# A change to a kernel

A Trainium2 kernel in raw Bass. Each change is traced through the code before it is run; then its result is given, and at the end why.

## The inputs

From the reference program:

~~~python
kernel_name = 'mk_prb_d1_jaxref_r8_047af4'
~~~

The reference program's inputs, by name, type and shape:

~~~text
L0_attn_x: float32 [2, 1024, 128]
L0_attn_qkv_w: float32 [384, 128]
L0_attn_qkv_b: float32 [384]
L0_attn_out_w: float32 [128, 128]
L0_attn_out_b: float32 [128]
L0_ffn_ew: float32 [6, 3]
L0_ffn_act_w: float32 [6]
L0_ffn_We: float32 [20, 128, 128]
L0_ffn_be: float32 [20, 128]
L0_ffn_Wq: float32 [6, 128, 128]
L0_ffn_Wk: float32 [6, 128, 128]
L0_ffn_Wv: float32 [6, 128, 128]
L0_ffn_Wo: float32 [6, 128, 128]
L0_ffn_ln_g: float32 [128]
L0_ffn_ln_b: float32 [128]
~~~

## The kernel

This version passes the check below. Parts that the changes do not touch are left out, as marked.

~~~python
import concourse.bass as bass
from concourse import mybir
from contextlib import ExitStack
F32 = mybir.dt.float32
BF16 = mybir.dt.bfloat16
ACT = mybir.ActivationFunctionType
ALU = mybir.AluOpType
AX = mybir.AxisListType
D = 128
NB, S = 2, 1024
T = NB * S
TT = T // 128
TB = S // 128
CH = 512
NCH = S // CH
HA, DA = 16, 8
HB, DB = 8, 16
NODES, PREV = 6, 5
UP = 8
RING = 4
STAGES = 4
KROW = 96
MROW = KROW
KALL = KROW + 3
STRIP = 32
GQ = 256
VW = 32
LROW = 16
SCALE_A, SCALE_B = DA ** -0.5, DB ** -0.5
EPS_A, EPS_B = 1e-5, 1e-6
MASKED = -1e30
Q_ROWS = [(0, 3, 1), (3, 6, 2), (4, 5, 1)]
K_ROWS = [(2, 5, 1), (1, 6, 4), (0, 1, 1)]
def edges():
    first, out = 0, []
    for c in range(NODES):
        n = min(c + 1, PREV)
        out.append(((first + n - 1, first, first + n // 2), (c, c - n + 1, c - n + 1 + n // 2)))
        first += n
    return out
KEY_TILES = {"A": [[0], [1, 7], [2, 6], [3, 5], [4]], "B": [[j] for j in range(TB)]}
N_TILES = {kind: len(KEY_TILES[kind]) for kind in "AB"}
N_PROBS = {"A": 5, "B": 4}
MT_SLOT = {"A": 1, "B": 3}
def key_tiles(kind, i):
    out, at = [], 0
    for j in KEY_TILES[kind][i]:
        q0 = 128 * j if kind == "A" else 0
        out.append((j, at, q0))
        at += S - q0
    return out
def query_tiles(kind, i):
    if kind == "B":
        return [(i, 0, S)]
    return [(TB - 1 - j, at, at + S - q0) for j, at, q0 in key_tiles(kind, i)]
def width(kind, i):
    return query_tiles(kind, i)[-1][2]
def pieces(kind, i):
    return [(lo, min(lo + CH, width(kind, i))) for lo in range(0, width(kind, i), CH)]
def strip_blocks(kind, g):
    return [g, TB - 1 - g] if kind == "A" else [2 * g, 2 * g + 1]
def block_column(kind, t):
    g = next(g for g in range(S // GQ) if t in strip_blocks(kind, g))
    return g * GQ + strip_blocks(kind, g).index(t) * 128
def last_tile(kind, g):
    return [j for tiles in KEY_TILES[kind] for j in tiles if kind == "B" or j <= max(strip_blocks(kind, g))][-1]
N_PIECES = {k: sum(len(pieces(k, j)) for j in range(N_TILES[k])) for k in "AB"}
NODE_AT = {(4, 4): ("node", 0), (4, 6): ("node", 1)}
PREP_AT = {(1, 1): ("k", 0), (1, 5): ("k", 1), (5, 1): ("q", 0), (5, 5): ("q", 1),
           (6, 1): ("v", 0), (6, 5): ("v", 1)}
PREP_A_AT = {(2, 2): ("k", 0), (3, 2): ("k", 1), (4, 2): ("q", 0), (5, 2): ("q", 1),
             (6, 2): ("v", 0), (6, 4): ("v", 1)}
XA_AT = {(1, 1): ("xa", 0), (1, 5): ("xa", 1), (2, 1): ("xa", 2), (2, 5): ("xa", 3)}
FIN_AT = {(4, 4): ("lnode", 0), (4, 6): ("lnode", 1), (5, 1): ("fin", 0), (5, 5): ("fin", 1)}
TAIL_AT = {(0, 2): ("direct", 0), (0, 4): ("skip", 0), (0, 6): ("skip", 1), (1, 2): ("direct", 1),
           (1, 4): ("contexts", 0), (1, 5): ("contexts", 1), (1, 6): ("turned", 0), (1, 7): ("turned", 1)}
N_LATE = 3
WO = D + 1
START_AT = {(0, 0): ("bias", 1), (0, 1): ("bias", 2), (0, 2): ("bias", 3),
            (0, 4): ("rot", 8), (1, 2): ("rot", 9), (1, 4): ("rot", 10), (2, 2): ("rot", 11),
            (2, 4): ("rot", 12), (3, 2): ("rot", 13), (3, 4): ("rot", 14), (4, 2): ("rot", 15),
            (4, 4): ("va", 2), (5, 2): ("va", 3)}
KINDS = ["A0", "AL", "AZ", "B0", "BL", "BE", "T"]
TIMES = {"A0": 1, "AL": NB * HA // UP - 2, "AZ": 1, "B0": 1, "BL": (NODES - 1) * NB, "BE": 1, "T": 1}
EXTRA = {"A0": START_AT, "AL": {}, "AZ": PREP_A_AT, "B0": PREP_AT, "BL": {**NODE_AT, **PREP_AT},
         "BE": {**XA_AT, **FIN_AT}, "T": {}}
PREPARES = ("AZ", "B0", "BL")
CUT_AT = {**{k: {} for k in ("A0", "AL", "BE", "T")}, "AZ": {3: [0], 4: [1], 5: [2], 6: [3]},
          "B0": {1: [0], 2: [1], 5: [2], 6: [3]}, "BL": {1: [0], 2: [1], 5: [2], 6: [3]}}
READ_AT = {"B0": {2: [0], 3: [1]}, "BL": {2: [0]}, "BE": {2: [0]}}
SPREAD_AT = {"B0": 4, "BL": 3, "BE": 3, "T": 0}
NORM_AT = {"B0": 7, "BL": 4, "BE": 4}
STEPS = {k: 3 if k == "T" else UP for k in KINDS}
TURNS = {k: N_TILES["A"] if k[0] == "A" else TB for k in KINDS}
def step_at(kind, which, turn):
    if which is None:
        return None
    turns = [0, 2, 3, 5, 6] if which == "A" and kind[0] != "A" else list(range(N_TILES[which]))
    return turns.index(turn) if turn in turns else None
def which_turns(kind):
    return "A" if kind[0] == "A" else "B"
def kind_at(kind, k, lag):
    if k - lag >= 0:
        return None if kind == "T" else kind[0]
    return {"A0": None, "AL": "A", "AZ": "A", "B0": "A", "BL": "B", "BE": "B", "T": "B"}[kind]
class Count:
    def __init__(self, **per):
        self.per = {k: per.get(k, 0) for k in KINDS}
    def before(self, kind, r):
        n = sum(self.per[x] * TIMES[x] for x in KINDS[:KINDS.index(kind)])
        return n + r * self.per[kind] if TIMES[kind] > 1 and self.per[kind] else n
    def after(self, kind, r):
        return self.before(kind, r) + self.per[kind]
def pieces_before(kind, k):
    return sum(N_PIECES[kind_at(kind, u, 2)] for u in range(k) if kind_at(kind, u, 2))
def steps_before(kind, k, lag):
    return sum(N_TILES[kind_at(kind, u, lag)] for u in range(k) if kind_at(kind, u, lag))
PHASES = Count(A0=1, AL=1, AZ=1, B0=1, BL=1, BE=1)
PIECES = Count(**{k: pieces_before(k, STEPS[k]) for k in KINDS})
MAXIMA = Count(**{k: steps_before(k, UP, 0) for k in KINDS if k != "T"})
ADDED = Count(**{k: steps_before(k, STEPS[k], 2) for k in KINDS})
PREPS = Count(AZ=1, B0=1, BL=1)
PREP_STEPS = Count(**{k: len(EXTRA[k]) for k in ("AZ", "B0", "BL")})
NODE_PHASES = Count(BL=1)
NORMS = Count(B0=NB, BL=1, BE=1, T=1)
CUR_COPIES = Count(BL=4)
CUR_FIRST = 2
FINISH = [(0, TB), (TB, TB // 2), (TB + TB // 2, TB // 2)]
N_CONST = 12 + 2 * RING
def added(kind, r, k):
    if k < -3:
        return ADDED.before(kind, r) - (N_TILES[kind_at(kind, 0, 3)] if kind_at(kind, 0, 3) else 0)
    return ADDED.before(kind, r) + steps_before(kind, k + 3, 2)
def piece_no(kind, k, j):
    which = kind_at(kind, k, 2)
    return pieces_before(kind, k) + sum(len(pieces(which, t)) for t in range(j))
def prep_no(kind, what, w):
    return [v for _, v in sorted(EXTRA[kind].items())].index((what, w)) + 1
def dual_attention_kernel(nc, x, w_qk, w_va, w_oa, b_a, out_b, cos, sin, ew, act_w, we_t, we_q,
                          be, wq, wk, wv, wo, ln_g, ln_b, out):
    ctx = ExitStack()
    with ctx:
        def sb(name, shape, dt=F32):
            return ctx.enter_context(nc.sbuf_tensor(name, shape, dt))
        def pb(name, shape, dt=F32):
            return ctx.enter_context(nc.psum_tensor(name, shape, dt))
        def sem(name):
            return ctx.enter_context(nc.semaphore(name))
        qk_dram = {"A": nc.dram_tensor("dram_qk_a", (2, 6, NB * HA * DA, S), BF16).ap(),
                   "B": nc.dram_tensor("dram_qk_b", (2, 6, NB * HB * DB, S), BF16).ap()}
        raw_dram = {"A": nc.dram_tensor("dram_raw_a", (NB * HA, 128, GQ), F32).ap(),
                    "B": nc.dram_tensor("dram_raw_b", (NB * HB, 128, GQ), F32).ap()}
        rec_dram = {"A": nc.dram_tensor("dram_rec_a", (NB, HA, S), F32).ap(),
                    "B": nc.dram_tensor("dram_rec_b", (NB, HB, S), F32).ap()}
# ... lines 155 to 188 left out
        ewb = sb("ewb", [128, NODES * 3])
        actb = sb("actb", [128, NODES])
        be_sb = sb("be_sb", [128, NODES * 3])
        vbias = sb("vbias", [128, NODES * 3])
        row_o = sb("row_o", [1, 128])
        rec_h = sb("rec_h", [128, TB])
        lng = sb("lng", [128, D])
        lnb = sb("lnb", [128, D])
        stats = sb("stats", [128, TT * 6])
        mv = sb("mv", [128, TT * 2])
        rstd = sb("rstd", [128, TT])
        power = sb("power", [128, TT])
        zeros = sb("zeros", [128, CH])
        fin = sb("fin", [128, T])
# ... lines 203 to 210 left out
        cps = pb("cps", [128, CH])
        misc = pb("misc", [128, CH])
        sems = ("wqk_in wa_in wb_in dve_const pool_const ln_stats ln_pow xn_ready xt_ps xt_sb dve_order rot_ps rot_done "
                "rope_full rope_hi rope_res rope_mid a_low va_ps va_sb comp_ps comp_sb wo_ready bias_ps bias_used x_ready "
                "cur_ready s1_ready max_done max_parts "
                "mt_ready mrow_sb s2_ready exp_done pv_done ctx_sb vs_ready prep_ps prep_full parts_done v_ready "
                "node_ready vsrc_in sums_in ctx_in rec_ready rec_out rec_in ctx_ready last_ctx lnode_ps lnode_sb spread_zero spread_in dir_ps dir_used base_ps base_sb base_t xa_ps xa_done fin_ps fin_sb "
                "fin_stats fin_pow out_ready stored")
        (wqk_in, wa_in, wb_in, dve_const, pool_const, ln_stats, ln_pow, xn_ready, xt_ps, xt_sb, dve_order, rot_ps, rot_done,
         rope_full, rope_hi, rope_res, rope_mid, a_low, va_ps, va_sb, comp_ps, comp_sb, wo_ready, bias_ps,
         bias_used, x_ready, cur_ready, s1_ready, max_done,
         max_parts, mt_ready, mrow_sb, s2_ready, exp_done, pv_done, ctx_sb, vs_ready, prep_ps, prep_full,
         parts_done, v_ready, node_ready, vsrc_in, sums_in, ctx_in, rec_ready, rec_out, rec_in, ctx_ready, last_ctx, lnode_ps, lnode_sb, spread_zero, spread_in,
         dir_ps, dir_used, base_ps, base_sb, base_t, xa_ps,
         xa_done, fin_ps, fin_sb, fin_stats, fin_pow, out_ready, stored) = [sem(n) for n in sems.split()]
        x_in = [sem(f"x_in{n}") for n in range(NB)]
        qk_in = [sem(f"qk_in{n}") for n in range(RING)]
        mrow_in = [sem(f"mrow_in{n}") for n in range(RING)]
        ctx_out = [sem(f"ctx_out{n}") for n in range(2)]
        written = sem("written")
        a_written = [sem(f"a_written{n}") for n in range(STAGES)]
# ... lines 232 to 237 left out
        misc_rows = misc[0:3 * TB, 0:64].bitcast(BF16)
        def need(eng, s, value):
            if isinstance(value, int) and value <= 0:
                return
            eng.wait_ge(s, value)
        def walk(phase):
            phase("A0", 0, 0, 0)
            for r in range(TIMES["AL"]):
                phase("AL", r, 0, 0)
            phase("AZ", 0, 0, 0)
            phase("B0", 0, 0, 1)
            for c in range(1, NODES):
                for b in range(NB):
                    phase("BL", (c - 1) * NB + b, c, b)
            phase("BE", 0, 0, 0)
            phase("T", 0, 0, 1)
        def head_row(kind, r, k, b):
            if kind[0] == "A" or kind == "B0" and k < 0:
                return {"A0": 0, "AL": r * UP + UP, "AZ": 3 * UP, "B0": 4 * UP}[kind] + k
            here = {"B0": 0, "BL": b * -1 + 1, "BE": 1, "T": 0}[kind]
            other = {"B0": 1, "BL": b, "BE": 0, "T": 1}[kind]
            return here * HB + k if 0 <= k < UP else other * HB + k % UP
        block = ctx.enter_context(nc.Block())
        @block.sync
        def _(sp):
            xt = x.rearrange("(t p) d -> p t d", p=128)
            def load_x(h):
                sp.dma_start(xtok[:, h * S:(h + 1) * S].rearrange("p (t d) -> p t d", d=D),
                             xt[:, h * TB:(h + 1) * TB, :]).then_inc(x_in[h], 16)
# ... lines 267 to 286 left out
            def write_parts(which, n, rows, op, w, done, parts_ready, only=(0, 1, 2)):
                for part in only:
                    lo, hi, step = (Q_ROWS, K_ROWS)[op][part]
                    groups = len(range(lo, hi, step))
                    sp.wait_ge(*parts_ready[part])
                    sp.dma_start(qk_dram[which][op, lo:hi:step, rows, w * CH:(w + 1) * CH
                                                ].rearrange("r p s -> p r s"),
                                 parts[n % STAGES][:, part:part + 1, :].broadcast_to([128, groups, CH])
                                 ).then_inc(done, 16)
            def write_a(n, only=(0, 1, 2)):
                b, w, op = n // (2 * NCH), n // 2 % NCH, n % 2
                write_parts("A", n, slice(b * 128, (b + 1) * 128), op, w, a_written[n % STAGES],
                            [(rope_hi, n + 1), (rope_mid, n + 1), (a_low, n + 1)], only)
# ... lines 300 to 307 left out
            def load_unit(kind, r, k, b):
                which = "B" if kind[0] == "B" or (kind, k) == ("AZ", UP) else "A"
                row = 0 if (kind, k) == ("AZ", UP) else head_row(kind, r, k, b)
                dims, slot = (DA, DB)[which == "B"], k % RING
                if k < UP:
                    need(sp, pv_done, added(kind, r, k - RING))
                else:
                    need(sp, written, 4 * 3 * 16 * PREPS.after(kind, r))
                for op, dst in ((0, qs[slot]), (1, ks[slot])):
                    sp.dma_start(dst[0:6 * dims, :],
                                 qk_dram[which][op, :, bass.ds(row * dims, dims), :]
                                 ).then_inc(qk_in[slot], 16)
# ... lines 320 to 322 left out
            def store(n):
                t0, tiles = FINISH[n]
                sp.wait_ge(out_ready, n + 1)
                sp.dma_start(out.rearrange("(t p) d -> p t d", p=128)[:, t0:t0 + tiles, :],
                             fin[:, t0 * D:(t0 + tiles) * D].rearrange("p (t d) -> p t d", d=D)).then_inc(stored, 16)
            def norm_batches(kind, b):
                return {"B0": [0, 1], "BL": [b], "BE": [0], "T": [1]}.get(kind, [])
            def normed(kind):
                which, heads, width = ("A", HA, DA) if kind == "B0" else ("B", HB, DB)
                return which, heads, heads - N_LATE * (kind == "T"), width
            def read_before(kind, r, b, which_of, what):
                which, heads, some, width = normed(kind)
                cols = heads * S // 128
                for n in which_of:
                    batch = norm_batches(kind, b)[n]
                    raw = raw_dram[which][bass.ds(batch * heads, some), :, :]
                    if what == "sums":
                        sp.dma_start(sums[0:some * S // cols, n * cols:(n + 1) * cols],
                                     raw[:, LROW:128:VW, :].rearrange("h g (a n) -> h g a n", n=cols)
                                     ).then_inc(sums_in, 16)
                        continue
                    dst = ctx_a[:, n * S:(n + 1) * S] if which == "A" else ctx_b
                    for g in range(S // GQ):
                        sp.dma_start(dst[0:some * width, g * GQ:(g + 1) * GQ], raw[:, g * VW:g * VW + width, :]
                                     ).then_inc(ctx_in, 16)
            def spread_reciprocals(kind, r, b):
                which, heads, some, width = normed(kind)
                cols = heads * S // 128
                sp.wait_ge(rec_ready, NORMS.after(kind, r))
                for n, batch in enumerate(norm_batches(kind, b)):
                    sp.dma_start(rec_dram[which][bass.ds(batch, 1), 0:some, :].rearrange("o h (a n) -> (o h a) n", n=cols),
                                 sums[0:some * S // cols, n * cols:(n + 1) * cols]).then_inc(rec_out, 16)
            def read_reciprocals(kind, r, b):
                which, heads, some, width = normed(kind)
                sp.wait_ge(rec_out, 16 * NORMS.after(kind, r))
                for n, batch in enumerate(norm_batches(kind, b)):
                    dst = table[:, n * S:(n + 1) * S] if which == "A" else rec_b[0:some * width, :]
                    src = rec_dram[which][bass.ds(batch, 1), 0:some, :].rearrange("o h n -> (o h) n")
                    sp.dma_start(dst, src.unsqueeze(1).broadcast_to([some, width, S])).then_inc(rec_in, 16)
            def phase(kind, r, c, b):
                ph = PHASES.before(kind, r)
                for k in range(STEPS[kind]):
# ... lines 365 to 377 left out
                        for s in ctx_out if k == min(READ_AT[kind]) else ():
                            sp.wait_ge(s, 16 * (UP // 2) * ph)
                        sp.wait_ge(prep_ps, PREP_STEPS.before(kind, r))
                        read_before(kind, r, b, READ_AT[kind][k], "sums")
                    if kind == "T" and k == SPREAD_AT[kind]:
                        spread_reciprocals(kind, r, b)
                    if k == UP - 1 and kind not in ("A0", "BE", "T"):
                        load_unit(kind, r, UP, b)
                    if kind_at(kind, k, 1):
                        sp.wait_ge(mrow_sb, u)
                        sp.dma_start(qs[(k - 1) % RING][MROW:KALL, :].rearrange("a (i n) -> a i n", n=128),
                                     mrows[(k - 1) % 2][:, :]).then_inc(mrow_in[(k - 1) % RING], 16)
                    if k == SPREAD_AT.get(kind):
# ... lines 391 to 393 left out
                    if kind == "BE" and UP - N_LATE <= k:
                        n = k - (UP - N_LATE)
                        sp.wait_ge(spread_zero, 1)
                        for g in range(4):
                            sp.dma_start(late_wo[g * VW:g * VW + DB, n, g, 0:D], last_wo[k * DB:(k + 1) * DB, :]
                                         ).then_inc(spread_in, 16)
                    if kind == "BE" and k == UP - 1:
                        for n in range(2):
                            sp.wait_ge(ctx_out[n], 16 * ((UP // 2) * (ph + 1) - 1 - n))
                        sp.wait_ge(lnode_ps, NCH)
                        read_before("T", 0, 1, [0], "sums")
                        read_before("T", 0, 1, [0], "contexts")
                    if kind == "A0" and 3 <= k < 3 + 2 * NCH:
                        write_a(2 * NCH + k - 3)
                    if kind == "A0" and k == UP - 1:
                        for s in a_written:
                            sp.wait_ge(s, 2 * 3 * 16)
                    if kind in PREPARES and k == 5:
                        need(sp, node_ready, 2 * NODE_PHASES.after(kind, r))
                        need(sp, prep_ps, PREP_STEPS.before(kind, r))
                        sp.dma_start(vsrc[:, :], srcT[:, bass.ds((c + 1) // 2 * T + b * S, S)]
                                     ).then_inc(vsrc_in, 16)
                    for n in CUT_AT[kind].get(k, []):
                        g = 4 * PREPS.before(kind, r) + n
                        write_parts("B", n, bass.ds(b * 128, 128), 1 - n // 2, n % 2, written,
                                    [(parts_done, 4 * g + 1), (parts_done, 4 * g + 3), (parts_done, 4 * g + 4)])
                    if k == UP - 1 and kind == "A0":
                        load_unit(kind, r, UP, b)
            walk(phase)
            for n in range(1, len(FINISH)):
                store(n)
            sp.wait_ge(stored, 16 * len(FINISH))
            for n in range(2):
                sp.wait_ge(ctx_out[n], 16 * (UP // 2 * (NB * HA // UP + NODES * NB) - 1 - n))
            sp.wait_ge(written, 4 * 3 * 16 * NODES * NB)
            sp.wait_ge(rec_out, 16 * NORMS.after("T", 0))
        @block.gpsimd
        def _(pool):
# ... lines 432 to 463 left out
            def low_part(n):
                pool.wait_ge(rope_mid, n + 1)
                pl.tensor_tensor(parts[n % STAGES][:, 2, :], full[n % STAGES][:, :], parts[n % STAGES][:, 1, :],
                                 ALU.subtract).then_inc(a_low, 1)
            def deviations(n):
                t0, tiles = FINISH[n]
                pool.wait_ge(fin_stats, n + 1)
                pl.tensor_tensor(rstd[:, t0:t0 + tiles], rstd[:, t0:t0 + tiles], power[:, t0:t0 + tiles], ALU.pow
                                 ).then_inc(fin_pow, 1)
            def rest(n):
                pool.wait_ge(rope_hi, n + 1)
                pl.tensor_tensor(full[n % STAGES][:, :], full[n % STAGES][:, :], parts[n % STAGES][:, 0, :],
                                 ALU.subtract).then_inc(rope_res, 1)
# ... lines 477 to 482 left out
            def phase(kind, r, c, b):
                ph = PHASES.before(kind, r)
                for k in range(STEPS[kind]):
                    u = UP * ph + k
                    if kind_at(kind, k, 1):
# ... lines 488 to 491 left out
                        pool.wait_ge(max_parts, 4 * v + 1)
                        pl.tensor_tensor(mres[:, :], nm[:, :], mp[:, 0:TB], ALU.subtract).then_inc(max_parts, 1)
                        pool.wait_ge(max_parts, 4 * v + 2)
                        pl.tensor_tensor(mp[:, TB:2 * TB], mres[:, :], zeros[:, 0:TB], ALU.add).then_inc(max_parts, 1)
                        pool.wait_ge(max_parts, 4 * v + 3)
                        pl.tensor_tensor(mp[:, 2 * TB:3 * TB], mres[:, :], mp[:, TB:2 * TB],
                                         ALU.subtract).then_inc(max_parts, 1)
                    if kind != "T":
                        which = kind[0]
# ... lines 501 to 504 left out
                        if kind in ("A0", "AL") and k == 0:
                            pool.wait_ge(va_sb, TT // 4 if kind == "AL" else TB // 4)
                        if which == "B":
                            pool.wait_ge(v_ready, NCH * PREPS.before(kind, r))
                        src = (vtok_a, vtok_b)[which == "B"][:, :].rearrange("p (t d) -> p t d", d=D)
                        pl.tensor_copy(vs[k % RING][:, :, 0:dims],
                                       src[:, bass.ds(batch * TB, TB), bass.ds(head * dims, dims)]
                                       ).then_inc(vs_ready, 1)
                    if kind == "A0" and k == 0:
                        pool.wait_ge(bias_used, 4)
                        xt3 = xtok[:, :].rearrange("p (t d) -> p t d", d=D)
                        pl.tensor_tensor(xt3, xt3, lnb[:, :].unsqueeze(1).broadcast_to([128, TT, D]), ALU.add
                                         ).then_inc(x_ready, 1)
                    if kind == "A0" and 2 <= k < 2 + 2 * NCH:
                        n = 2 * NCH + k - 2
# ... lines 520 to 566 left out
        def _(act):
            def transposed(g):
                act.wait_ge(xt_ps, g + 1)
                nc.scalar.copy(srcT[:, g * CH:(g + 1) * CH], half[g]).then_inc(xt_sb, 1)
            def high_part(n):
                act.wait_ge(rope_full, n + 1)
                need(act, a_written[n % STAGES], 3 * 16 * (n // STAGES))
                nc.scalar.copy(parts[n % STAGES][:, 0, :], full[n % STAGES][:, :]).then_inc(rope_hi, 1)
            def middle_part(n):
                act.wait_ge(rope_res, n + 1)
                nc.scalar.copy(parts[n % STAGES][:, 1, :], full[n % STAGES][:, :]).then_inc(rope_mid, 1)
            def values_a(g):
                act.wait_ge(va_ps, g + 1)
                nc.scalar.copy(vtok_a[:, g * CH:(g + 1) * CH], half[2 + g]).then_inc(va_sb, 1)
            def products(n):
                for w in range(3):
                    act.wait_ge(comp_ps, n + 1)
                    nc.scalar.activation(comp[:, (5 * n + w) * D:(5 * n + w + 1) * D],
                                         half[n % 4][:, w * D:(w + 1) * D], ACT.Copy,
                                         scale=ewb[:, 3 * n + w:3 * n + w + 1]).then_inc(comp_sb, 1)
# ... lines 587 to 601 left out
            def phase(kind, r, c, b):
                ph = PHASES.before(kind, r)
                for k in range(STEPS[kind]):
                    u = UP * ph + k
                    for i in range(TURNS[kind]):
                        if i == MT_SLOT[which_turns(kind)] + 1 and kind_at(kind, k, 1):
                            act.wait_ge(mt_ready, u)
                            need(act, mrow_in[(k - 3) % RING], 16 * (2 * ph + (k - 3) // RING + 1)
                                 if kind_at(kind, k, 3) else 0)
# ... lines 611 to 613 left out
                        if j is not None:
# ... lines 615 to 618 left out
                            for n, (lo, hi) in enumerate(pieces(which, j)):
                                bank = (piece_no(kind, k, j) + n) % 2
                                act.wait_ge(s2_ready, x0 + n + 1)
                                nc.scalar.activation(buf[:, lo:hi], s2[bank][:, 0:hi - lo], ACT.Exp,
                                                     scale=scale).then_inc(exp_done, 1)
                        if i == 0 and kind_at(kind, k, 3):
                            act.wait_ge(pv_done, added(kind, r, k - 3))
                            if (kind, k) == ("T", 2):
                                act.wait_ge(dir_ps, 1)
                            else:
                                need(act, ctx_out[(k - 3) % 2], 16 * ((UP // 2) * ph + (k - 3) // 2))
                            nc.scalar.copy(csb[(k - 3) % 2][:, :], cps[:, 0:GQ]).then_inc(ctx_sb, 1)
                        if kind == "A0" and 2 <= k < 2 + 2 * NCH and i == 1:
                            high_part(2 * NCH + k - 2)
                        if kind == "A0" and 2 <= k < 2 + 2 * NCH and i == 3:
# ... lines 634 to 637 left out
            def extra(kind, r, c, b, ph, what, w):
                if what == "va":
                    act.wait_ge(va_ps, w + 1)
                    nc.scalar.copy(vtok_a[:, w * CH:(w + 1) * CH], misc[:, :]).then_inc(va_sb, 1)
                elif what == "fin":
                    act.wait_ge(fin_ps, w + 1)
                    nc.scalar.copy(fin[:, w * CH:(w + 1) * CH], misc[:, :]).then_inc(fin_sb, 1)
            walk(phase)
        @block.vector
        def _(dve):
            ve = nc.vector
            order = [0]
            def after(ins):
                order[0] += 1
                ins.then_inc(dve_order, 1)
                dve.wait_ge(dve_order, order[0])
            def moments(src, t0, tiles):
                for t in range(t0, t0 + tiles):
                    last = ve.bn_stats(stats[:, 6 * t:6 * t + 6], src[:, t * D:(t + 1) * D])
                after(last)
                for t in range(t0, t0 + tiles):
                    last = ve.bn_aggr(mv[:, 2 * t:2 * t + 2], stats[:, 6 * t:6 * t + 6])
                after(last)
# ... lines 661 to 702 left out
            def biases(w):
                dve.wait_ge(bias_ps, w + 1)
                if w == 0:
                    ve.tensor_tensor(vbias[:, :], misc[:, 0:3 * NODES], ewb[:, :], ALU.mult).then_inc(bias_used, 1)
                    dve.wait_ge(bias_used, 1)
                    after(ve.tensor_copy(bias_b[:, :], vbias[:, :]))
# ... lines 709 to 718 left out
            def last_moments(n):
                t0, tiles = FINISH[n]
                if n == 0:
                    dve.wait_ge(fin_sb, NCH)
                moments(fin, t0, tiles)
                ve.tensor_scalar_add(rstd[:, t0:t0 + tiles], mv[:, 2 * t0 + 1:2 * (t0 + tiles):2], EPS_B
                                     ).then_inc(fin_stats, 1)
            def finish(n):
                t0, tiles = FINISH[n]
                dve.wait_ge(fin_pow, n + 1)
                for t in range(t0, t0 + tiles):
                    last = ve.tensor_scalar(fin[:, t * D:(t + 1) * D], fin[:, t * D:(t + 1) * D], mv[:, 2 * t:2 * t + 1],
                                            rstd[:, t:t + 1], ALU.subtract, ALU.mult)
                after(last)
                cols = slice(t0 * D, (t0 + tiles) * D)
                f3 = fin[:, cols].rearrange("p (t d) -> p t d", d=D)
                after(ve.tensor_tensor(f3, f3, lng[:, :].unsqueeze(1).broadcast_to([128, tiles, D]), ALU.mult))
                ve.tensor_tensor(fin[:, cols], fin[:, cols], xtok[:, cols], ALU.add).then_inc(out_ready, 1)
            def take_projection(kind, r, c, b, ph, what, w):
                dve.wait_ge(prep_ps, PREP_STEPS.before(kind, r) + prep_no(kind, what, w))
                if what == "v":
                    need(dve, vs_ready, UP * ph)
                    ve.tensor_copy(vtok_b[:, bass.ds(b * TB * D + w * CH, CH)], misc[:, :]).then_inc(v_ready, 1)
                    return
                dve.wait_ge(cur_ready, CUR_FIRST + CUR_COPIES.after(kind, r))
                if what == "node":
                    ve.tensor_scalar(srcT[:, bass.ds(c * T + b * S + w * CH, CH)], misc[:, :], cur_bias[:, 2:3], None,
                                     ALU.add).then_inc(node_ready, 1)
                    return
                need(dve, written, 4 * 3 * 16 * PREPS.before(kind, r))
# ... lines 749 to 751 left out
            def phase(kind, r, c, b):
# ... lines 753 to 755 left out
                for k in range(STEPS[kind]):
                    u = UP * ph + k
                    for i in range(TURNS[kind]):
# ... lines 759 to 789 left out
                        if what == "xa":
                            dve.wait_ge(x_ready, 1)
                            dve.wait_ge(xa_ps, g + 1)
                            ve.tensor_tensor(xtok[:, g * CH:(g + 1) * CH], misc[:, :], xtok[:, g * CH:(g + 1) * CH],
                                             ALU.add).then_inc(xa_done, 1)
            walk(phase)
            def late_head(n, t0, tiles):
                for t in range(t0, t0 + tiles):
                    at = t % 3 * WO
                    if t % 3 == 0 or t == t0:
                        some = min(3 - t % 3, t0 + tiles - t)
                        after(ve.reciprocal(rec_h[:, t:t + some],
                                            late[t // 3][:, at + D:at + D + (some - 1) * WO + 1:WO]))
                    dst = fin[:, S + t * D:S + (t + 1) * D]
                    if n == 0:
                        last = ve.tensor_scalar(dst, late[t // 3][:, at:at + D], rec_h[:, t:t + 1], None, ALU.mult)
                    else:
                        last = ve.scalar_tensor_tensor(dst, late[t // 3][:, at:at + D], rec_h[:, t:t + 1], dst,
                                                       ALU.mult, ALU.add)
                return last
            def take_late(n):
                dve.wait_ge(dir_ps, n + 1)
                last = late_head(n, 0, TB)
                last.then_inc(dir_used, 1)
                dve.wait_ge(dir_used, n + 1)
            dve.wait_ge(sums_in, 16 * NORMS.after("T", 0))
            cols, rows = HB * S // 128, (HB - N_LATE) * 128 // HB
            ve.reciprocal(sums[0:rows, 0:cols], sums[0:rows, 0:cols]).then_inc(rec_ready, 1)
            last_moments(0)
            take_late(0)
            finish(0)
            rows = slice(0, (HB - N_LATE) * DB)
            dve.wait_ge(rec_in, 16 * NORMS.after("T", 0))
            dve.wait_ge(ctx_in, 16 * (S // GQ) * NORMS.after("T", 0))
            for w in range(NCH):
                cols = slice(w * CH, (w + 1) * CH)
                ve.tensor_tensor(ctx_b[rows, cols], ctx_b[rows, cols], rec_b[rows, cols], ALU.mult
                                 ).then_inc(last_ctx, 1)
            take_late(1)
            for w in range(NCH):
                dve.wait_ge(base_ps, w + 1)
                dve.wait_ge(fin_ps, NCH)
                ve.tensor_scalar(full[w][:, :], base[w], bias_b[:, 3 * NODES - 1:3 * NODES], None, ALU.add
                                 ).then_inc(base_sb, 1)
            for w in range(NCH):
                dve.wait_ge(base_t, w + 1)
                tok = slice(S + w * CH, S + (w + 1) * CH)
                after(ve.tensor_tensor(fin[:, tok], base[w], fin[:, tok], ALU.add))
            dve.wait_ge(dir_ps, N_LATE)
            for n in range(1, len(FINISH)):
                after(late_head(N_LATE - 1, FINISH[n][0] - TB, FINISH[n][1]))
                last_moments(n)
            for n in range(1, len(FINISH)):
                finish(n)
        @block.tensor
        def _(pe):
            te = nc.tensor
            def mm(dst, lhsT, rhs, start=True, stop=True):
                return te.matmul(dst, lhsT, rhs, start=start, stop=stop)
            def mm_strips(dst, lhsT, rhs, start=True, stop=True):
                for c0 in range(0, 128, STRIP):
                    last = te.matmul(dst[c0:c0 + STRIP, :], lhsT[:, c0:c0 + STRIP], rhs, start=start, stop=stop,
                                     tile_position=(0, c0))
                return last
            pe.wait_ge(pool_const, 4)
            def transposes(batch):
                for t in range(batch * TB, (batch + 1) * TB):
                    pe.wait_ge(xn_ready, t + 1)
                    last = te.transpose(half[t // 4][:, t % 4 * 128:(t % 4 + 1) * 128], xn[:, t * D:(t + 1) * D],
                                        ident[:, :])
                    if t % 4 == 3:
                        last.then_inc(xt_ps, 1)
            def rotate(m, bank):
                chunk, w = m // 4, m % 4
                mm(bank[:, :], w_a[:, w * D:(w + 1) * D], srcT[:, chunk * CH:(chunk + 1) * CH]).then_inc(rot_ps, 1)
            def values_a(g, bank):
                for t in range(4):
                    last = mm(bank[:, t * D:(t + 1) * D], srcT[:, (4 * g + t) * D:(4 * g + t + 1) * D],
                              w_a[:, 4 * D:5 * D])
                last.then_inc(va_ps, 1)
            def products(n):
                need(pe, va_sb, min(n - 1, 2))
                need(pe, comp_sb, 3 * (n - 3))
                for w in range(3):
                    last = mm(half[n % 4][:, w * D:(w + 1) * D], we_t_sb[:, (3 * n + w) * D:(3 * n + w + 1) * D],
                              w4_sb[:, (w * NODES + n) * D:(w * NODES + n + 1) * D])
                last.then_inc(comp_ps, 1)
# ... lines 877 to 947 left out
            def bank_free(kind, r, k, i, extra):
                uses = [(u, MT_SLOT[which_turns(kind)], 0, "mt", u) for u in range(STEPS[kind]) if kind_at(kind, u, 1)]
                uses = sorted(uses + [(*at, 1, *v) for at, v in EXTRA[kind].items()])
                n = [x[:3] for x in uses].index((k, i, int(extra)))
                if n:
                    need(pe, *release(kind, r, *uses[n - 1][3:]))
                else:
                    need(pe, mrow_sb, UP * PHASES.before(kind, r) - 1)
            def extra(kind, r, c, b, what, w):
# ... lines 957 to 983 left out
                elif what == "xa":
                    pe.wait_ge(ctx_ready, NB)
                    for t in range(4):
                        at = 4 * w // TB * S + block_column("A", (4 * w + t) % TB)
                        last = mm_strips(misc[:, t * D:(t + 1) * D], ctx_a[:, at:at + 128], w_a[:, 5 * D:6 * D])
                    last.then_inc(xa_ps, 1)
                elif what == "lnode":
                    pe.wait_ge(ctx_ready, NORMS.after(kind, r))
                    mm_strips(misc[:, :], last_wo, ctx_b[:, cols], stop=False)
                    mm_strips(misc[:, :], last_we, srcT[:, (NODES - 1) * T + w * CH:(NODES - 1) * T + (w + 1) * CH],
                              start=False).then_inc(lnode_ps, 1)
                else:
                    pe.wait_ge(lnode_sb, w + 1)
                    turned(misc, full[w]).then_inc(fin_ps, 1)
            def turned(bank, src):
                for t in range(4):
                    last = te.transpose(bank[:, t * D:(t + 1) * D], src[:, t * D:(t + 1) * D], ident[:, :])
                return last
            def late_head(n):
                pe.wait_ge(ctx_sb, UP * PHASES.before("T", 0) - N_LATE + n + 1)
                pe.wait_ge(spread_in, 16 * 4 * N_LATE)
                pe.wait_ge(spread_zero, 1 + N_LATE)
                pe.wait_ge(max_done, MAXIMA.before("T", 0))
                need(pe, dir_used, n)
                for t in range(TB):
                    at = t % 3 * WO
                    last = mm(late[t // 3][:, at:at + WO], csb[(UP - N_LATE + n) % 2][:, t % 2 * 128:(t % 2 + 1) * 128],
                              late_wo[:, n, t // 2, :])
                last.then_inc(dir_ps, 1)
            def tail(what, w):
                cols = slice(w * CH, (w + 1) * CH)
                src = (NODES - 1) * T + S + w * CH
                rows = (HB - N_LATE) * DB
                if what == "direct":
                    late_head(w)
                elif what == "skip":
                    pe.wait_ge(mrow_sb, UP * PHASES.before("T", 0))
                    mm_strips(base[w], last_we, srcT[:, src:src + CH], stop=False)
                elif what == "contexts":
                    pe.wait_ge(last_ctx, w + 1)
                    mm_strips(base[w], last_wo[0:rows, :], ctx_b[0:rows, cols], start=False).then_inc(base_ps, 1)
                else:
                    pe.wait_ge(base_sb, w + 1)
                    turned(base[w], full[w]).then_inc(base_t, 1)
            def score_piece(kind, r, k, j, n):
                which = kind_at(kind, k, 2)
# ... lines 1030 to 1083 left out
                        if (k, i) in EXTRA[kind]:
                            bank_free(kind, r, k, i, True)
                            extra(kind, r, c, b, *EXTRA[kind][k, i])
                        if kind == "T" and (k, i) in TAIL_AT:
                            tail(*TAIL_AT[k, i])
            walk(phase)
            late_head(N_LATE - 1)
def rotation_tables():
    import numpy as np
    half = DA // 2
    inv = (1.0 / np.float32(10000.0) ** (np.arange(half, dtype=np.float32) / np.float32(half))).astype(np.float32)
    angles = np.outer(np.arange(S, dtype=np.float32), inv).astype(np.float32)
    cos, sin = np.cos(angles).T, np.sin(angles).T
    cos = np.tile(np.concatenate([cos, cos]), (HA, 1))
    sin = np.tile(np.concatenate([-sin, sin]), (HA, 1))
    return np.ascontiguousarray(cos, dtype=np.float32), np.ascontiguousarray(sin, dtype=np.float32)
def kernel(**inputs):
# ... lines 1101 to 1105 left out
    w, bias = a["attn_qkv_w"], a["attn_qkv_b"]
# ... lines 1107 to 1126 left out
    args = [nc.dram_tensor(f"in_{k}", v.shape, mybir.dt.from_np(v.dtype), kind="ExternalInput").ap()
            for k, v in arrays.items()]
    out = nc.dram_tensor("out", (T, D), F32, kind="ExternalOutput").ap()
# ... lines 1130 to 1133 left out
~~~

## The check

Each version is built for the chip and then run in the instruction-level simulator with its race detector on. The run must end, and the outputs must be finite and agree with the reference within bounds. A version can fail by a data race, a semaphore race, a deadlock, NaN or inf, wrong values, a read of memory that it has not written, or a refusal by the build. The simulator fills memory that was never written with NaN and refuses most reads of bytes that still belong to an earlier tile.

## Change 1, to the kernel above

~~~diff
--- before.py
+++ after.py
@@ -72,8 +72,9 @@
              (6, 2): ("v", 0), (6, 4): ("v", 1)}
 XA_AT = {(1, 1): ("xa", 0), (1, 5): ("xa", 1), (2, 1): ("xa", 2), (2, 5): ("xa", 3)}
 FIN_AT = {(4, 4): ("lnode", 0), (4, 6): ("lnode", 1), (5, 1): ("fin", 0), (5, 5): ("fin", 1)}
-TAIL_AT = {(0, 2): ("direct", 0), (0, 4): ("skip", 0), (0, 6): ("skip", 1), (1, 2): ("direct", 1),
-           (1, 4): ("contexts", 0), (1, 5): ("contexts", 1), (1, 6): ("turned", 0), (1, 7): ("turned", 1)}
+TAIL_AT = {(0, 1): ("direct", 0), (0, 2): ("direct", 1), (0, 4): ("skip", 0), (0, 6): ("skip", 1),
+           (1, 1): ("direct", 2), (1, 2): ("direct", 3), (1, 4): ("contexts", 0), (1, 6): ("contexts", 1)}
+LATE_TILES = [(0, 5), (5, 3)]
 N_LATE = 3
 WO = D + 1
 START_AT = {(0, 0): ("bias", 1), (0, 1): ("bias", 2), (0, 2): ("bias", 3),
@@ -125,7 +126,7 @@
 NORMS = Count(B0=NB, BL=1, BE=1, T=1)
 CUR_COPIES = Count(BL=4)
 CUR_FIRST = 2
-FINISH = [(0, TB), (TB, TB // 2), (TB + TB // 2, TB // 2)]
+FINISH = [(0, TB)] + [(TB + t0, tiles) for t0, tiles in LATE_TILES]
 N_CONST = 12 + 2 * RING
 def added(kind, r, k):
     if k < -3:
@@ -192,6 +193,7 @@
         vbias = sb("vbias", [128, NODES * 3])
         row_o = sb("row_o", [1, 128])
         rec_h = sb("rec_h", [128, TB])
+        shift = sb("shift", [128, TB])
         lng = sb("lng", [128, D])
         lnb = sb("lnb", [128, D])
         stats = sb("stats", [128, TT * 6])
@@ -214,14 +216,14 @@
                 "rope_full rope_hi rope_res rope_mid a_low va_ps va_sb comp_ps comp_sb wo_ready bias_ps bias_used x_ready "
                 "cur_ready s1_ready max_done max_parts "
                 "mt_ready mrow_sb s2_ready exp_done pv_done ctx_sb vs_ready prep_ps prep_full parts_done v_ready "
-                "node_ready vsrc_in sums_in ctx_in rec_ready rec_out rec_in ctx_ready last_ctx lnode_ps lnode_sb spread_zero spread_in dir_ps dir_used base_ps base_sb base_t xa_ps xa_done fin_ps fin_sb "
+                "node_ready vsrc_in sums_in ctx_in rec_ready rec_out rec_in ctx_ready last_ctx lnode_ps lnode_sb spread_zero spread_in dir_ps dir_used shift_ready fin_hat base_ps base_sb base_t xa_ps xa_done fin_ps fin_sb "
                 "fin_stats fin_pow out_ready stored")
         (wqk_in, wa_in, wb_in, dve_const, pool_const, ln_stats, ln_pow, xn_ready, xt_ps, xt_sb, dve_order, rot_ps, rot_done,
          rope_full, rope_hi, rope_res, rope_mid, a_low, va_ps, va_sb, comp_ps, comp_sb, wo_ready, bias_ps,
          bias_used, x_ready, cur_ready, s1_ready, max_done,
          max_parts, mt_ready, mrow_sb, s2_ready, exp_done, pv_done, ctx_sb, vs_ready, prep_ps, prep_full,
          parts_done, v_ready, node_ready, vsrc_in, sums_in, ctx_in, rec_ready, rec_out, rec_in, ctx_ready, last_ctx, lnode_ps, lnode_sb, spread_zero, spread_in,
-         dir_ps, dir_used, base_ps, base_sb, base_t, xa_ps,
+         dir_ps, dir_used, shift_ready, fin_hat, base_ps, base_sb, base_t, xa_ps,
          xa_done, fin_ps, fin_sb, fin_stats, fin_pow, out_ready, stored) = [sem(n) for n in sems.split()]
         x_in = [sem(f"x_in{n}") for n in range(NB)]
         qk_in = [sem(f"qk_in{n}") for n in range(RING)]
@@ -381,7 +383,10 @@
                         read_before(kind, r, b, READ_AT[kind][k], "sums")
                     if kind == "T" and k == SPREAD_AT[kind]:
                         spread_reciprocals(kind, r, b)
-                    if k == UP - 1 and kind not in ("A0", "BE", "T"):
+                    if (kind, r, k) == ("AL", 0, UP - 1):
+                        for s in a_written:
+                            sp.wait_ge(s, 2 * 3 * 16)
+                    if k == UP - 1 and kind not in ("BE", "T"):
                         load_unit(kind, r, UP, b)
                     if kind_at(kind, k, 1):
                         sp.wait_ge(mrow_sb, u)
@@ -405,9 +410,6 @@
                         read_before("T", 0, 1, [0], "contexts")
                     if kind == "A0" and 3 <= k < 3 + 2 * NCH:
                         write_a(2 * NCH + k - 3)
-                    if kind == "A0" and k == UP - 1:
-                        for s in a_written:
-                            sp.wait_ge(s, 2 * 3 * 16)
                     if kind in PREPARES and k == 5:
                         need(sp, node_ready, 2 * NODE_PHASES.after(kind, r))
                         need(sp, prep_ps, PREP_STEPS.before(kind, r))
@@ -417,8 +419,6 @@
                         g = 4 * PREPS.before(kind, r) + n
                         write_parts("B", n, bass.ds(b * 128, 128), 1 - n // 2, n % 2, written,
                                     [(parts_done, 4 * g + 1), (parts_done, 4 * g + 3), (parts_done, 4 * g + 4)])
-                    if k == UP - 1 and kind == "A0":
-                        load_unit(kind, r, UP, b)
             walk(phase)
             for n in range(1, len(FINISH)):
                 store(n)
@@ -510,7 +510,7 @@
                         pl.tensor_copy(vs[k % RING][:, :, 0:dims],
                                        src[:, bass.ds(batch * TB, TB), bass.ds(head * dims, dims)]
                                        ).then_inc(vs_ready, 1)
-                    if kind == "A0" and k == 0:
+                    if kind == "A0" and k == 6:
                         pool.wait_ge(bias_used, 4)
                         xt3 = xtok[:, :].rearrange("p (t d) -> p t d", d=D)
                         pl.tensor_tensor(xt3, xt3, lnb[:, :].unsqueeze(1).broadcast_to([128, TT, D]), ALU.add
@@ -624,7 +624,7 @@
                         if i == 0 and kind_at(kind, k, 3):
                             act.wait_ge(pv_done, added(kind, r, k - 3))
                             if (kind, k) == ("T", 2):
-                                act.wait_ge(dir_ps, 1)
+                                act.wait_ge(dir_ps, len(LATE_TILES))
                             else:
                                 need(act, ctx_out[(k - 3) % 2], 16 * ((UP // 2) * ph + (k - 3) // 2))
                             nc.scalar.copy(csb[(k - 3) % 2][:, :], cps[:, 0:GQ]).then_inc(ctx_sb, 1)
@@ -643,6 +643,13 @@
                     act.wait_ge(fin_ps, w + 1)
                     nc.scalar.copy(fin[:, w * CH:(w + 1) * CH], misc[:, :]).then_inc(fin_sb, 1)
             walk(phase)
+            for n in range(1, len(FINISH)):
+                t0, tiles = FINISH[n]
+                act.wait_ge(shift_ready, n)
+                for t in range(t0, t0 + tiles):
+                    last = nc.scalar.activation(fin[:, t * D:(t + 1) * D], fin[:, t * D:(t + 1) * D], ACT.Identity,
+                                                bias=shift[:, t - TB:t - TB + 1], scale=rstd[:, t:t + 1])
+                last.then_inc(fin_hat, 1)
         @block.vector
         def _(dve):
             ve = nc.vector
@@ -725,11 +732,12 @@
                                      ).then_inc(fin_stats, 1)
             def finish(n):
                 t0, tiles = FINISH[n]
-                dve.wait_ge(fin_pow, n + 1)
-                for t in range(t0, t0 + tiles):
-                    last = ve.tensor_scalar(fin[:, t * D:(t + 1) * D], fin[:, t * D:(t + 1) * D], mv[:, 2 * t:2 * t + 1],
-                                            rstd[:, t:t + 1], ALU.subtract, ALU.mult)
-                after(last)
+                if n == 0:
+                    dve.wait_ge(fin_pow, 1)
+                    for t in range(t0, t0 + tiles):
+                        last = ve.tensor_scalar(fin[:, t * D:(t + 1) * D], fin[:, t * D:(t + 1) * D],
+                                                mv[:, 2 * t:2 * t + 1], rstd[:, t:t + 1], ALU.subtract, ALU.mult)
+                    after(last)
                 cols = slice(t0 * D, (t0 + tiles) * D)
                 f3 = fin[:, cols].rearrange("p (t d) -> p t d", d=D)
                 after(ve.tensor_tensor(f3, f3, lng[:, :].unsqueeze(1).broadcast_to([128, tiles, D]), ALU.mult))
@@ -808,10 +816,10 @@
                                                        ALU.mult, ALU.add)
                 return last
             def take_late(n):
-                dve.wait_ge(dir_ps, n + 1)
-                last = late_head(n, 0, TB)
-                last.then_inc(dir_used, 1)
-                dve.wait_ge(dir_used, n + 1)
+                for p, (t0, tiles) in enumerate(LATE_TILES):
+                    dve.wait_ge(dir_ps, 2 * n + p + 1)
+                    late_head(n, t0, tiles).then_inc(dir_used, 1)
+                    dve.wait_ge(dir_used, 2 * n + p + 1)
             dve.wait_ge(sums_in, 16 * NORMS.after("T", 0))
             cols, rows = HB * S // 128, (HB - N_LATE) * 128 // HB
             ve.reciprocal(sums[0:rows, 0:cols], sums[0:rows, 0:cols]).then_inc(rec_ready, 1)
@@ -835,11 +843,17 @@
                 dve.wait_ge(base_t, w + 1)
                 tok = slice(S + w * CH, S + (w + 1) * CH)
                 after(ve.tensor_tensor(fin[:, tok], base[w], fin[:, tok], ALU.add))
-            dve.wait_ge(dir_ps, N_LATE)
             for n in range(1, len(FINISH)):
-                after(late_head(N_LATE - 1, FINISH[n][0] - TB, FINISH[n][1]))
+                dve.wait_ge(dir_ps, 2 * (N_LATE - 1) + n)
+                after(late_head(N_LATE - 1, *LATE_TILES[n - 1]))
                 last_moments(n)
             for n in range(1, len(FINISH)):
+                t0, tiles = FINISH[n]
+                dve.wait_ge(fin_pow, n + 1)
+                ve.scalar_tensor_tensor(shift[:, t0 - TB:t0 - TB + tiles], mv[:, 2 * t0:2 * (t0 + tiles):2], -1.0,
+                                        rstd[:, t0:t0 + tiles], ALU.mult, ALU.mult).then_inc(shift_ready, 1)
+            for n in range(1, len(FINISH)):
+                dve.wait_ge(fin_hat, n)
                 finish(n)
         @block.tensor
         def _(pe):
@@ -999,13 +1013,14 @@
                 for t in range(4):
                     last = te.transpose(bank[:, t * D:(t + 1) * D], src[:, t * D:(t + 1) * D], ident[:, :])
                 return last
-            def late_head(n):
+            def late_head(m):
+                n, (t0, tiles) = m // 2, LATE_TILES[m % 2]
                 pe.wait_ge(ctx_sb, UP * PHASES.before("T", 0) - N_LATE + n + 1)
                 pe.wait_ge(spread_in, 16 * 4 * N_LATE)
                 pe.wait_ge(spread_zero, 1 + N_LATE)
                 pe.wait_ge(max_done, MAXIMA.before("T", 0))
-                need(pe, dir_used, n)
-                for t in range(TB):
+                need(pe, dir_used, m - 1)
+                for t in range(t0, t0 + tiles):
                     at = t % 3 * WO
                     last = mm(late[t // 3][:, at:at + WO], csb[(UP - N_LATE + n) % 2][:, t % 2 * 128:(t % 2 + 1) * 128],
                               late_wo[:, n, t // 2, :])
@@ -1087,7 +1102,10 @@
                         if kind == "T" and (k, i) in TAIL_AT:
                             tail(*TAIL_AT[k, i])
             walk(phase)
-            late_head(N_LATE - 1)
+            for w in range(NCH):
+                tail("turned", w)
+            for p in range(len(LATE_TILES)):
+                late_head(2 * (N_LATE - 1) + p)
 def rotation_tables():
     import numpy as np
     half = DA // 2
~~~

### Trace

1. The hunks, in order.
- `TAIL_AT`: four "direct" calls (0..3), "contexts" moves to (1,4),(1,6), "turned" leaves the table; `LATE_TILES = [(0, 5), (5, 3)]`.
- `FINISH` becomes [(0,8),(8,5),(13,3)].
- New SBUF `shift` [128,8] fp32; new semaphores `shift_ready`, `fin_hat`.
- SP: the `a_written` wait moves to ("AL",0,7); A0's `load_unit(kind, r, UP, b)` moves up.
- Pool: the `xtok += lnb` step moves from A0 k=0 to k=6.
- ACT: the T,2 wait becomes `dir_ps >= 2`; a new tail of Identity activations on `fin`.
- DVE: `finish` normalises only n=0; `take_late` runs in two parts; the tail writes `shift`.
- PE: `late_head(m)` runs in parts, waits `dir_used >= m-1`; "turned" and parts 4, 5 follow `walk`.

2. PSUM `late`, the split. PE writes `late[t // 3][:, at:at + WO]` with `at = t % 3 * 129`; three results take 387 fp32 columns, 1548 bytes. Tiles 0-2 go to `late[0]`, 3-5 to `late[1]`, 6-7 to `late[2]`. Part 0 is t=0..4: all of `late[0]`, and `late[1]` columns 0..257. Part 1 is t=5..7: `late[1]` columns 258..386, and `late[2]`. Both parts therefore use `late[1]`. The definition of `late` is left out (lines 203-210, 232-237). An operand start of `late[1]` such that columns 257 and 258 fall in different banks would need a view that straddles a bank edge at exactly that column; the grouping by three, 387 of 512 columns, points to one bank per entry.

3. Who orders the two parts on `late[1]`? PE waits `need(pe, dir_used, m - 1)`; each call ends with `last.then_inc(dir_ps, 1)`.
- m=0: no `dir_used` wait; `dir_ps` becomes 1.
- m=1: `need` with value 0 returns. The other waits (`ctx_sb`, `spread_in`, `spread_zero`, `max_done`) have the same values as for m=0 and are already met. PE writes t=5 into `late[1][:, 258:387]`.
- DVE `take_late(0)`, p=0: waits `dir_ps >= 1` only, then reads `late[1]` for t=3,4 (the reciprocal on columns 128 and 257, then `tensor_scalar` on 0..127 and 129..256), all 128 partitions.
No semaphore orders the PE write of m=1 against these reads. The bytes are disjoint; the bank and quadrants are shared. The Trainium skill, page "PSUM — Partial Sum Buffer", states that a TensorE write and a VectorE read on one bank × quadrant collide even at disjoint columns, and that PSUM must be guarded by bank rather than by address. This suspicion stays open.

4. The later parts.
- m=2 at (1,1) waits `dir_used >= 1`: DVE has finished part 0 of head 0. It rewrites `late[0]` and `late[1]` 0..257, while DVE goes straight on to part 1 of head 0 (`dir_ps >= 2`, met) and reads `late[1]` column 386 and 258..385. Both engines are released by the same event, and both touch `late[1]`.
- m=3 waits `dir_used >= 2`; DVE `take_late(1)` p=0 needs only `dir_ps >= 3` and reads `late[1]`.
- m=4 waits `dir_used >= 3`. It comes after `tail("turned", w)`, which waits `base_sb`, raised after `take_late(1)` has ended with `dir_used >= 4`; this one is ordered.
- m=5 waits `dir_used >= 4`, met at once, and writes t=5 into `late[1]`, while DVE after `dir_ps >= 5` reads t=0..4.
Byte reuse is ordered: part m overwrites the columns of part m-2, whose reads end at `dir_used = m-1`. Bank sharing is unordered for m=1, 2, 3 and 5. The original waited `dir_used >= n` for a whole head, and DVE waited for all eight tiles.

5. The DVE indices under the split. For t0=0, tiles=5: t=0 gives `some = 3`, t=3 gives `min(3, 2) = 2`, so `rec_h` 0..4. For t0=5, tiles=3: t=5 gives `at = 258`, `some = 1`, column 386; t=6 gives `min(3, 2) = 2`. `rec_h` 5..7 is written before each use, and `dst` covers `fin` tiles 8..15, matching the new `FINISH`.

6. `csb` reuse. At T, k=2, ACT writes `csb[1]`, which head n=0 reads as `csb[(8 - 3 + 0) % 2]`. Both parts of head 0 are done at `dir_ps = 2`, the new wait. Head 1 reads `csb[0]`, head 2 the new `csb[1]` after `ctx_sb`. This closes.

7. Cycles. m=2 needs `dir_used >= 1`, which needs `sums_in`, `fin_sb` and `dir_ps >= 1`, all earlier. "contexts" needs `last_ctx`, raised before `take_late(1)`; `take_late(1)` needs `dir_ps` 3 and 4, issued at (1,1),(1,2), ahead of (1,4). `base_sb` precedes "turned", `base_t` precedes DVE's wait on `dir_ps >= 5`. ACT's tail waits `shift_ready`, which needs `fin_pow` 2 and 3 from Pool, fed by `fin_stats`. No printed wait forms a cycle; `turn` is left out.

8. The new normalisation. `shift = (mean × -1) × rstd`, with `mv[:, 16:26:2]` for n=1 and `mv[:, 26:32:2]` for n=2, widths 5 and 3, into `shift` 0..4 and 5..7. `rstd` is final after `fin_pow >= n+1`; all operands are SBUF fp32 from partition 0. The Trainium skill, page "ScalarE: Activation LUTs", gives `func(scale * in + bias)` with per-partition pointers, so ACT yields `(fin - mean) × rstd`. ACT's in-place write follows `shift_ready >= n`; DVE resumes after `fin_hat >= n`. `shift` is written before its first read, and costs 32 bytes per partition.

9. SP loads. A0's `load_unit(.., UP, ..)` loads row 8 with `dims = 8`, rows 64..71 of `qk_dram["A"]`, batch 0, written by `write_a` 0..3. Batch 1 starts at row 16, which is `head_row("AL", 0, 8)` = 0 + 8 + 8; the moved wait for 96 on each `a_written` stands directly before it. `write_a` 4..7 touches rows 128..255 only. The wait for batch 0's writes lies in left-out lines (300-307); loads of rows 0..7 depend on it too. The `need(sp, written, ...)` value is 0 here. No new hazard shows in the printed lines.

10. Pool at k=6. `x_ready` is awaited in BE before "xa", and `finish` reads `xtok` later on DVE. `bias_used >= 4` is reached by the steps at A0 (0,0)-(0,2). Other readers of `xtok` are in left-out lines.

11. Weighing. Values, counts and waits agree everywhere except in steps 3-4. Tiles 3, 4 and 5 share `late[1]`, and PE's write of one part is unordered against DVE's read of the other, first at m=1 against `take_late(0)` p=0, then at m=2, 3 and 5. The remaining doubt is the unprinted layout of `late` and whether the detector works by bank or by byte. The forecast is a PSUM bank conflict, reported as a data race.

Verdict before the run: it fails with a data race (chance of passing: 30 in 100).

### Result

The version failed with a data race.

~~~text
PsumBankConflict: PSUM bank conflict (core 0): DVE READ(s1_1) and the earlier PE WRITE(s1_1) both use PSUM bank 3, partitions 0-31, and nothing orders them: the earlier instruction is PE instruction #21177 and engine DVE is only synchronized with PE instructions through #21164.
Prior Instruction I-37670 :  PE Matmult wait:S[max_done]>=928 out=[dt.float32@s1_1_set+770:[[1024, 128], [1, 129]]] in=[dt.float32@ctx_a_set+258:[[2048, 128], [1, 129]], dt.float32@csb1_set+128:[[256, 128], [1, 128]]] start_tensor_calc=True stop_tensor_calc=True tile_size=(128, 128) tile_position=(0, 0) 
Current Instruction I-11664 : DVE Reciprocal out=[dt.float32@rec_h_set+3:[[8, 128], [1, 2]]] in=[dt.float32@s1_1_set+640:[[1024, 128], [129, 2]]]  update:S[dve_order]++1
~~~

## Trying a fix

Steps 3 and 4 found it: PE's `out` at s1_1+770 is t=5 of part 1, DVE's Reciprocal at s1_1+640 is t=3, 4 of part 0, both bank 3. Parts must own whole `late` entries, so `LATE_TILES` has to split at a multiple of three.

~~~diff
--- before.py
+++ after.py
@@ -75,5 +75,5 @@
 TAIL_AT = {(0, 1): ("direct", 0), (0, 2): ("direct", 1), (0, 4): ("skip", 0), (0, 6): ("skip", 1),
            (1, 1): ("direct", 2), (1, 2): ("direct", 3), (1, 4): ("contexts", 0), (1, 6): ("contexts", 1)}
-LATE_TILES = [(0, 5), (5, 3)]
+LATE_TILES = [(0, 6), (6, 2)]
 N_LATE = 3
 WO = D + 1
~~~

Part 0 now owns `late[0]` and `late[1]`, part 1 only `late[2]`; `dir_used >= m - 1` orders each rewrite after the reads of part m-2. `FINISH`, `shift` and `rec_h` follow with widths 6 and 2, and the counts of parts stay the same. The risk is the unprinted layout of `late[2]`, or a later fault in the new ACT and DVE tail that this stop hid. Passing is likely. Chance of passing: 87 in 100.

The patched version passed the check.

The run confirms that the check finds no conflict or later fault; the patched version was not run on a chip. The patch cures the fault, keeping two parts and their overlap; it gives up only the 5 and 3 sizes. "has to split" is too strong: `need(pe, dir_used, m)` would also order the parts, without that overlap, but only with one more increment. The printed code raises `dir_used` only to 4, in `take_late(0)` and `take_late(1)`, so m=5 would never be released unless VectorE also raised it after its reads of part m=4. That `late[2]` has its own bank rests on left-out lines.

## Why change 1 failed

The rule that decides the case is the message's: two engines that use one PSUM bank and quadrant need an order between them, though their bytes are disjoint. The Trainium skill, page "PSUM — Partial Sum Buffer", agrees: on a chip an overlap raises `PSUM_COLLISION` even at disjoint columns, and colliding reads mostly return wrong data. Before the change, VectorE waited for all eight tiles and PE waited `dir_used >= n`.

The trace in hindsight. The forecast was right. Step 3 decided it, by finding the write of tile 5 unordered against the reciprocal on `late[1]`. Step 2 inferred one bank per `late` entry; the message confirms that columns 128 to 386 of `late[1]` share a bank and that the detector works by bank. The run stopped before the conflicts of step 4 at m=2, 3 and 5 could be reported; in the patched version the two parts share no `late` entry. Steps 7, 9 and 10 rested in part on left-out lines, and those hunks stand in the patched version, which passed with them; no run tested one of them alone.

To carry over. When a producer–consumer handoff through PSUM is split into parts that overlap in time, map each part's tiles to banks and check that no bank and quadrant is written by TensorE for one part while VectorE reads it for another; disjoint columns do not protect.
